# Transformer layer: layernorm, parallel causal attention and sine-modulated feed-forward, residual sum

A Trainium2 kernel in raw Bass for eight cores, and a series of changes to it. Each change is traced through the code, then its result is given.

Each of eight cores handles two sequences, 4096 tokens in sixteen groups of 256, with the bf16 weights kept in SBUF. A slot loop issues one `f1` unit per slot (eight matmuls, a ScalarE sine, a VectorE combine and a relu into an `rb` buffer), and some slots later `f2` turns accumulate W2 products in the four `psO` banks. Layernorm (past the first four tiles), QKV, logits, softmax and weighted sums are placed in chosen slots through `plan` and share the two `psA` banks; `wo_share` adds the attention projection into an open `psO` group. `evict` adds the banks onto the residual in `X`, and `store` writes it out. Order between queues comes from tokens: `mark` raises an engine's semaphore, `Landing` counts 16 per DMA, and `after` puts a wait on a queue unless that queue has already waited for as much.

## The reference

~~~python
import numpy as np
import jax
import jax.numpy as jnp
def _softmax(x, axis=-1):
    return jax.nn.softmax(x, axis=axis)
def _gelu(x):
    return jax.nn.gelu(x, approximate=True)
def _silu(x):
    return jax.nn.silu(x)
def _sigmoid(x):
    return jax.nn.sigmoid(x)
def _layernorm(x, axis=-1, eps=1e-5):
    m = jnp.mean(x, axis=axis, keepdims=True)
    v = jnp.var(x, axis=axis, keepdims=True)
    return (x - m) / jnp.sqrt(v + eps)
def _scatter_add(tgt, idx, src, axis=0):
    return tgt.at[idx].add(src)
def _segment_sum(src, seg, n):
    return jax.ops.segment_sum(src, seg, n)
kernel_name = 'mk_prb_d1_jaxref_1024_3d6b6d'
def setup_inputs(seed: int = 0):
    np.random.seed(seed)
    _w = jnp.asarray
    def _L0_attn_setup():
        import jax, jax.numpy as jnp
        import numpy as np
        D_K = 128
        key = jax.random.key(seed)
        ks = jax.random.split(key, 5)
        B, T, D = (4, 2048, 1024)
        scale = 0.02
        return {'x': jax.random.normal(ks[0], (B, T, D), dtype=jnp.float32), 'Wq': jax.random.normal(ks[1], (D, D_K), dtype=jnp.float32) * scale, 'Wk': jax.random.normal(ks[2], (D, D_K), dtype=jnp.float32) * scale, 'Wv': jax.random.normal(ks[3], (D, D_K), dtype=jnp.float32) * scale, 'Wo': jax.random.normal(ks[4], (D_K, D), dtype=jnp.float32) * scale}
    _L0_attn_in = _L0_attn_setup()
    def _L0_ffn_setup():
        import jax, jax.numpy as jnp
        import numpy as np
        B, S, D_MODEL, D_FF = (4, 2048, 1024, 4096)
        def _quantum_transform(hidden, theta, w_real, w_imag):
            imag = w_imag * jnp.sin(theta + hidden * 0.1)
            quantum_phase = jnp.cos(theta) * w_real + jnp.sin(theta) * w_imag
            return hidden + quantum_phase * imag * 0.1
        key = jax.random.key(seed)
        ks = jax.random.split(key, 8)
        return {'x': jax.random.normal(ks[0], (B, S, D_MODEL), dtype=jnp.float32), 'W1': jax.random.normal(ks[1], (D_MODEL, D_FF), dtype=jnp.float32) * (1.0 / np.sqrt(D_MODEL)), 'b1': jnp.zeros((D_FF,), dtype=jnp.float32), 'quantum_phases': jax.random.normal(ks[2], (D_FF,), dtype=jnp.float32) * (2.0 * np.pi), 'quantum_weights_real': jax.random.normal(ks[3], (D_FF,), dtype=jnp.float32) * 0.1, 'quantum_weights_imag': jax.random.normal(ks[4], (D_FF,), dtype=jnp.float32) * 0.1, 'W2': jax.random.normal(ks[5], (D_FF, D_MODEL), dtype=jnp.float32) * (1.0 / np.sqrt(D_FF)), 'b2': jnp.zeros((D_MODEL,), dtype=jnp.float32)}
    _L0_ffn_in = _L0_ffn_setup()
    _d = {
        "L0_attn_x": _L0_attn_in["x"],
        "L0_attn_Wq": _L0_attn_in["Wq"],
        "L0_attn_Wk": _L0_attn_in["Wk"],
        "L0_attn_Wv": _L0_attn_in["Wv"],
        "L0_attn_Wo": _L0_attn_in["Wo"],
        "L0_ffn_W1": _L0_ffn_in["W1"],
        "L0_ffn_b1": _L0_ffn_in["b1"],
        "L0_ffn_quantum_phases": _L0_ffn_in["quantum_phases"],
        "L0_ffn_quantum_weights_real": _L0_ffn_in["quantum_weights_real"],
        "L0_ffn_quantum_weights_imag": _L0_ffn_in["quantum_weights_imag"],
        "L0_ffn_W2": _L0_ffn_in["W2"],
        "L0_ffn_b2": _L0_ffn_in["b2"],
    }
    _x0 = _d["L0_attn_x"]
    _d["L0_attn_x"] = jax.random.normal(jax.random.fold_in(jax.random.key(seed), 1), (16, 2048, 1024), dtype=_x0.dtype)
    del _x0
    return _d
def reference(L0_attn_x, L0_attn_Wq, L0_attn_Wk, L0_attn_Wv, L0_attn_Wo, L0_ffn_W1, L0_ffn_b1, L0_ffn_quantum_phases, L0_ffn_quantum_weights_real, L0_ffn_quantum_weights_imag, L0_ffn_W2, L0_ffn_b2):
    def _L0_attn_ref(x, Wq, Wk, Wv, Wo):
        import jax, jax.numpy as jnp
        import numpy as np
        D_K = 128
        Q = x @ Wq
        K = x @ Wk
        V = x @ Wv
        d_k = Q.shape[-1]
        logits = jnp.einsum('bqd,bkd->bqk', Q, K) * d_k ** (-0.5)
        T = logits.shape[-1]
        causal = jnp.triu(jnp.ones((T, T), dtype=bool), k=1)
        logits = jnp.where(causal, -jnp.inf, logits)
        attn = jax.nn.softmax(logits, axis=-1)
        out = jnp.einsum('bqk,bkd->bqd', attn, V)
        return out @ Wo
    def _L0_ffn_ref(x, W1, b1, quantum_phases, quantum_weights_real, quantum_weights_imag, W2, b2):
        import jax, jax.numpy as jnp
        import numpy as np
        B, S, D_MODEL, D_FF = (4, 2048, 1024, 4096)
        def _quantum_transform(hidden, theta, w_real, w_imag):
            imag = w_imag * jnp.sin(theta + hidden * 0.1)
            quantum_phase = jnp.cos(theta) * w_real + jnp.sin(theta) * w_imag
            return hidden + quantum_phase * imag * 0.1
        hidden = jnp.einsum('bsd,df->bsf', x, W1) + b1
        q = _quantum_transform(hidden, quantum_phases, quantum_weights_real, quantum_weights_imag)
        act = jax.nn.relu(q)
        return jnp.einsum('bsf,fd->bsd', act, W2) + b2
    x = L0_attn_x
    xn = _layernorm(x, axis=-1)
    x = x + _L0_attn_ref(xn, L0_attn_Wq, L0_attn_Wk, L0_attn_Wv, L0_attn_Wo) + _L0_ffn_ref(xn, L0_ffn_W1, L0_ffn_b1, L0_ffn_quantum_phases, L0_ffn_quantum_weights_real, L0_ffn_quantum_weights_imag, L0_ffn_W2, L0_ffn_b2)
    return x
~~~

## The kernel

This version passes the check below.

~~~python
import math
import numpy as np
import ml_dtypes
from contextlib import ExitStack
import concourse.bass as bass
import concourse.mybir as mybir
from concourse.bass_utils import run_bass_kernel_spmd
F32 = mybir.dt.float32
BF16 = mybir.dt.bfloat16
AF = mybir.ActivationFunctionType
ALU = mybir.AluOpType
AX = mybir.AxisListType
NCORE = 8
T = 2048
D = 1024
DK = 128
DFF = 4096
NSEQ = 2
NTOK = NSEQ * T
NCD = D // 128
NCF = DFF // 128
GT = 256
NG = NTOK // GT
GPS = T // GT
QSCALE = float(DK) ** -0.5
LNEPS = 1e-5
LAG = 5
NRB = 12
XBAR = 3
XBAR_TILE = 5
WARM = 140
RELU_ACT = 16
HEAD = 2
NWIDE = 6
PIECES = (1,) * 20 + (2,) * 6
NPIECE = len(PIECES)
FIRST = [sum(PIECES[:p]) for p in range(NPIECE)]
PIECE_OF = [p for p in range(NPIECE) for _ in range(PIECES[p])]
MAGIC = 1.5 * 2.0 ** 23
PI_HI = 3.140625
PI_LO = math.pi - PI_HI
class Queue:
    def __init__(self, sem):
        self.sem = sem
        self.count = 0
        self.items = []
        self.passed = {}
    def after(self, *tokens):
        for tok in tokens:
            if tok is None:
                continue
            sem, value = tok
            if self.passed.get(sem.name, 0) >= value:
                continue
            self.passed[sem.name] = value
            self.items.append(lambda e, sem=sem, value=value: e.wait_ge(sem, value))
    def do(self, fn):
        self.items.append(fn)
    def mark(self, fn):
        self.count += 1
        self.items.append(lambda e: fn(e).then_inc(self.sem, 1))
        return (self.sem, self.count)
    def run(self, engine):
        for fn in self.items:
            fn(engine)
class Landing:
    def __init__(self, sem):
        self.sem = sem
        self.n = 0
    def start(self, queue, fn):
        self.n += 16
        queue.do(lambda e: fn(e).then_inc(self.sem, 16))
        return (self.sem, self.n)
def build_nc():
    nc = bass.Bass("TRN2", target_bir_lowering=False)
    def dram(name, shape, dt=F32, kind="ExternalInput"):
        return nc.dram_tensor(name, shape, dt, kind=kind).ap()
    x_in = dram("x", [NTOK, D])
    w1 = dram("w1", [D * DFF])
    w2 = dram("w2", [DFF * D])
    wqkv = dram("wqkv", [128, 3 * NCD * DK])
    wo = dram("wo", [DK, D])
    fpar = dram("fpar", [128, 4 * NCF + 8])
    b2rep = dram("b2rep", [128, D])
    maskd = dram("maskd", [128, 128], BF16)
    idn = dram("idn", [128, 128], BF16)
    out = dram("out", [NTOK, D], kind="ExternalOutput")
    with ExitStack() as ctx:
        def sbuf(name, shape, dt=F32):
            return ctx.enter_context(nc.sbuf_tensor(name, shape, dt))
        def psum(name, shape, dt=F32):
            return ctx.enter_context(nc.psum_tensor(name, shape, dt))
        def sem(name):
            return ctx.enter_context(nc.semaphore(name))
        W1_sb = sbuf("W1_sb", [128, NCD * DFF], BF16)
        W2_sb = sbuf("W2_sb", [128, NCF * D], BF16)
        Wqkv_sb = sbuf("Wqkv_sb", [128, 3 * NCD * DK], BF16)
        Wq_sb, Wk_sb, Wv_sb = (Wqkv_sb[:, i * NCD * DK:(i + 1) * NCD * DK]
                               for i in range(3))
        Wo_sb = sbuf("Wo_sb", [128, D], BF16)
        fp_sb = sbuf("fp_sb", [128, 4 * NCF + 8])
        fc_sb = fp_sb[:, 4 * NCF:4 * NCF + 8]
        Rp_sb = sbuf("Rp_sb", [128, NCF])
        ph_sb = sbuf("ph_sb", [128, NCF])
        idn_sb = sbuf("idn_sb", [128, 128], BF16)
        mask_sb = sbuf("mask_sb", [128, 128], BF16)
        X = [sbuf(f"X{i}", [128, D]) for i in range(5)]
        xn_tm = sbuf("xn_tm", [128, D], BF16)
        xn = [sbuf(f"xn{i}", [128, NCD * GT], BF16) for i in range(3)]
        Q_fm = sbuf("Q_fm", [128, GT], BF16)
        K_fm = sbuf("K_fm", [128, T], BF16)
        V_tm = sbuf("V_tm", [128, T], BF16)
        lg = sbuf("lg", [128, T])
        pr = sbuf("pr", [128, T], BF16)
        pT = sbuf("pT", [128, T], BF16)
        diag = sbuf("diag", [128, 128], BF16)
        o_fm = [sbuf(f"o_fm{i}", [128, GT], BF16) for i in range(2)]
        rb = [sbuf(f"rb{i}", [128, GT], BF16) for i in range(NRB)]
        ss = [sbuf(f"ss{i}", [128, GT], BF16) for i in range(2)]
        u2 = [sbuf(f"u2{i}", [128, GT]) for i in range(2)]
        bn = [sbuf(f"bn{i}", [128, 12]) for i in range(2)]
        mv = [sbuf(f"mv{i}", [128, 2]) for i in range(2)]
        rs = [sbuf(f"rs{i}", [128, 2]) for i in range(2)]
        mx = sbuf("mx", [128, 8])
        sm = [sbuf(f"sm{i}", [128, 2]) for i in range(2)]
        psO = [psum(f"psO{i}", [128, 512]) for i in range(4)]
        psW = [psum(f"psW{i}", [128, 512]) for i in range(2)]
        psA = [psum(f"psA{i}", [128, 512]) for i in range(2)]
        pe = Queue(sem("s_pe"))
        dve = Queue(sem("s_dve"))
        act = Queue(sem("s_act"))
        pool = Queue(sem("s_pool"))
        sp = Queue(sem("s_sp"))
        land = lambda name: Landing(sem(name))
        l_const = land("l_const")
        l_idn = land("l_idn")
        l_mask = land("l_mask")
        l_b2 = [land(f"l_b2_{i}") for i in range(5)]
        l_w1 = [land(f"l_w1_{i}") for i in range(NPIECE)]
        l_w2 = [land(f"l_w2_{i}") for i in range(NPIECE)]
        l_wqkv = land("l_wqkv")
        l_xt = land("l_xt")
        l_pt = land("l_pt")
        l_wo = land("l_wo")
        l_x = [land(f"l_x{i}") for i in range(5)]
        l_o = [[land(f"l_o{i}{h}") for h in range(2)] for i in range(5)]
        t_x = {}
        def load_x(tile, buf, *free):
            sp.after(*free)
            t_x[tile] = l_x[buf].start(sp, lambda e: e.dma_start(
                X[buf][:], x_in[tile * 128:(tile + 1) * 128, :]))
        t_const = l_const.start(sp, lambda e: e.dma_start(fp_sb[:], fpar))
        t_idn = l_idn.start(act, lambda e: e.dma_start(idn_sb[:], idn))
        for tile in range(4):
            load_x(tile, tile)
        t_mask = l_mask.start(sp, lambda e: e.dma_start(mask_sb[:], maskd))
        t_w1, t_w2 = {}, {}
        def load_w1(p):
            cols = NCD * PIECES[p] * 128
            src = w1[FIRST[p] * 128 * D:FIRST[p] * 128 * D + 128 * cols].rearrange(
                "(p c) -> p c", p=128)
            dst = W1_sb[:, FIRST[p] * D:FIRST[p] * D + cols]
            t_w1[p] = l_w1[p].start(pool, lambda e: e.dma_start(dst, src))
        def load_w2(p):
            cols = PIECES[p] * D
            src = w2[FIRST[p] * 128 * D:FIRST[p] * 128 * D + 128 * cols].rearrange(
                "(p c) -> p c", p=128)
            dst = W2_sb[:, FIRST[p] * D:FIRST[p] * D + cols]
            t_w2[p] = l_w2[p].start(pool, lambda e: e.dma_start(dst, src))
        def w1_block(c, k):
            p = PIECE_OF[c]
            at = FIRST[p] * D + (k * PIECES[p] + c - FIRST[p]) * 128
            return W1_sb[:, at:at + 128]
        t_ones = dve.mark(lambda e: e.memset(diag[:], 1.0))
        pe.after(t_ones)
        def idle_work(n):
            for _ in range(n):
                pe.do(lambda e: e.matmul(psO[3][:, 0:128], diag[:], diag[:], start=True,
                                         stop=True, skip_group_check=True))
        idle_work(WARM)
        b1c = fp_sb[:, 0:NCF]
        thc = fp_sb[:, NCF:2 * NCF]
        wrc = fp_sb[:, 2 * NCF:3 * NCF]
        wic = fp_sb[:, 3 * NCF:4 * NCF]
        tmp = [lg[:, i * NCF:(i + 1) * NCF] for i in range(6)]
        act.do(lambda e: e.preload_act_table_set("trig_and_small"))
        def angles():
            dve.after(t_const)
            k0 = dve.mark(lambda e: e.tensor_scalar(
                tmp[0], thc, 1.0 / math.pi, MAGIC, ALU.mult, ALU.add))
            dve.after(k0)
            k1 = dve.mark(lambda e: e.tensor_scalar(
                tmp[0], tmp[0], MAGIC, None, ALU.subtract))
            dve.after(k1)
            k2 = dve.mark(lambda e: e.scalar_tensor_tensor(
                tmp[1], tmp[0], -PI_HI, thc, ALU.mult, ALU.add))
            dve.after(k2)
            k3 = dve.mark(lambda e: e.scalar_tensor_tensor(
                tmp[1], tmp[0], -PI_LO, tmp[1], ALU.mult, ALU.add))
            act.after(k3)
            act.do(lambda e: e.activation(tmp[2], tmp[1], AF.Sin))
            t_sc = act.mark(lambda e: e.activation(
                tmp[3], tmp[1], AF.Sin, bias=fc_sb[:, 0:1]))
            return t_sc
        def phases(t_sc):
            dve.after(t_sc)
            k4 = dve.mark(lambda e: e.tensor_tensor(tmp[4], tmp[3], wrc, ALU.mult))
            k5 = dve.mark(lambda e: e.tensor_tensor(tmp[5], tmp[2], wic, ALU.mult))
            dve.after(k5)
            k6 = dve.mark(lambda e: e.tensor_tensor(tmp[4], tmp[4], tmp[5], ALU.add))
            dve.after(k6)
            t_rp = dve.mark(lambda e: e.scalar_tensor_tensor(
                Rp_sb[:], tmp[4], 0.1, wic, ALU.mult, ALU.mult))
            t_ph = dve.mark(lambda e: e.scalar_tensor_tensor(
                ph_sb[:], b1c, 0.1, tmp[1], ALU.mult, ALU.add))
            return t_rp, t_ph
        bank_no = [0]
        bank_free = [None, None]
        def take_bank():
            b = bank_no[0] % 2
            bank_no[0] += 1
            return b, bank_free[b]
        t_xn = {}
        xn_buf = [g % 3 for g in range(NG)]
        t_tm_free = {}
        f1_done = {}
        ln_ix = [0]
        def ln_stats(tile, buf):
            i = ln_ix[0] % 2
            ln_ix[0] += 1
            dve.after(t_x[tile])
            dve.do(lambda e: e.bn_stats(bn[i][:, 0:6], X[buf][:, 0:512]))
            t = dve.mark(lambda e: e.bn_stats(bn[i][:, 6:12], X[buf][:, 512:1024]))
            dve.after(t)
            t = dve.mark(lambda e: e.bn_aggr(mv[i][:], bn[i][:]))
            pool.after(t)
            t = pool.mark(lambda e: e.tensor_scalar(
                rs[i][:, 0:1], mv[i][:, 1:2], LNEPS, None, ALU.add))
            pool.after(t, t_const)
            t = pool.mark(lambda e: e.tensor_tensor(
                rs[i][:, 1:2], rs[i][:, 0:1], fc_sb[:, 1:2], ALU.pow))
            return i, t
        def ln_norm(buf, st, tm, tm_key):
            i, t = st
            dve.after(t, t_tm_free.get(tm_key))
            return dve.mark(lambda e: e.tensor_scalar(
                tm, X[buf][:], mv[i][:, 0:1], rs[i][:, 1:2],
                ALU.subtract, ALU.mult))
        def ln_transpose(tile, tm, tm_key, t_norm, copier):
            g, tt = divmod(tile, 2)
            b, free = take_bank()
            ps = psA[b][:].bitcast(BF16)
            pe.after(t_norm, t_idn, free)
            for k in range(NCD):
                fn = lambda e, k=k: e.transpose(
                    ps[:, k * 128:(k + 1) * 128], tm[:, k * 128:(k + 1) * 128],
                    idn_sb[:])
                if k < NCD - 1:
                    pe.do(fn)
            t = pe.mark(fn)
            t_tm_free[tm_key] = t
            copier.after(t, f1_done[g - 3] if g >= 3 else None)
            dst = xn[xn_buf[g]][:].rearrange("p (k n) -> p k n", k=NCD)[
                :, :, tt * 128:(tt + 1) * 128]
            src = ps.rearrange("p (k n) -> p k n", k=NCD)
            t_xn[g, tt] = bank_free[b] = copier.mark(
                (lambda e: e.copy(dst, src)) if copier is act else
                (lambda e: e.tensor_copy(dst, src)))
        def ln_move(tile, t_norm):
            g, tt = divmod(tile, 2)
            dst = xn[xn_buf[g]][:].rearrange("p (k n) -> p k n", k=NCD)[
                :, :, tt * 128:(tt + 1) * 128]
            sp.after(t_norm, f1_done[g - 3] if g >= 3 else None)
            t_xn[g, tt] = t_tm_free["tm"] = l_xt.start(
                sp, lambda e: e.dma_start_transpose(dst, xn_tm[:]))
        t_q, t_k, t_v = {}, {}, {}
        def qk(g):
            b, free = take_bank()
            xg = xn[xn_buf[g]]
            pe.after(t_xn[g, 0], t_xn[g, 1], t_wqkv, free)
            for col, w in ((0, Wq_sb), (GT, Wk_sb)):
                for k in range(NCD):
                    fn = lambda e, k=k, col=col, w=w: e.matmul(
                        psA[b][:, col:col + GT], w[:, k * DK:(k + 1) * DK],
                        xg[:, k * GT:(k + 1) * GT], start=(k == 0),
                        stop=(k == NCD - 1), skip_group_check=True)
                    if col == 0 or k < NCD - 1:
                        pe.do(fn)
            t = pe.mark(fn)
            pos = (g % GPS) * GT
            act.after(t)
            t_q[g] = act.mark(lambda e: e.activation(
                Q_fm[:], psA[b][:, 0:GT], AF.Copy, scale=QSCALE))
            t_k[g] = bank_free[b] = act.mark(lambda e: e.copy(
                K_fm[:, pos:pos + GT], psA[b][:, GT:2 * GT]))
        def vv(g):
            b, free = take_bank()
            xg = xn[xn_buf[g]]
            pe.after(t_wqkv, free)
            for tt in range(2):
                for k in range(NCD):
                    fn = lambda e, k=k, tt=tt: e.matmul(
                        psA[b][:, tt * 128:(tt + 1) * 128],
                        xg[:, k * GT + tt * 128:k * GT + (tt + 1) * 128],
                        Wv_sb[:, k * DK:(k + 1) * DK], start=(k == 0),
                        stop=(k == NCD - 1), skip_group_check=True)
                    if tt == 0 or k < NCD - 1:
                        pe.do(fn)
            t = pe.mark(fn)
            pos = (g % GPS) * GT
            act.after(t)
            t_v[g] = bank_free[b] = act.mark(lambda e: e.copy(
                V_tm[:, pos:pos + GT], psA[b][:, 0:GT]))
        state = {"exp": None, "pt": None, "pv": None}
        t_max, t_exp, t_diag, t_pt, t_o = {}, {}, {}, {}, {}
        wo_done = {}
        seg_w = lambda J, si: min((J % 16 + 1) * 128 - si * 512, 512)
        n_seg = lambda J: (J % 16) // 4 + 1
        def logits(J, si):
            g, half = divmod(J, 2)
            w = seg_w(J, si)
            last = si == n_seg(J) - 1
            b, free = take_bank()
            pe.after(t_q[g], t_k[g], free)
            t = pe.mark(lambda e: e.matmul(
                psA[b][:, 0:w], Q_fm[:, half * 128:(half + 1) * 128],
                K_fm[:, si * 512:si * 512 + w], start=True, stop=True,
                skip_group_check=True))
            dve.after(t, state["exp"])
            seen = w - 128 if last else w
            if seen:
                t = dve.mark(lambda e: e.tensor_scalar(
                    lg[:, si * 512:si * 512 + seen], psA[b][:, 0:seen], 1.0, None,
                    ALU.mult, ALU.max, accum_out=mx[:, si:si + 1]))
            if last:
                own = lg[:, si * 512 + seen:si * 512 + w]
                top = si + 1 if seen else si
                dve.after(t_mask)
                t = dve.mark(lambda e: e.tensor_tensor(
                    own, psA[b][:, seen:w], mask_sb[:], ALU.add))
                dve.after(t)
                t = dve.mark(lambda e: e.tensor_reduce(
                    mx[:, top:top + 1], own, AX.X, ALU.max))
                dve.after(t)
                t_max[J] = dve.mark(lambda e: e.tensor_reduce(
                    mx[:, 5:6], mx[:, 0:top + 1], AX.X, ALU.max, negate=True))
            bank_free[b] = t
        def expo(J):
            n = (J % 16 + 1) * 128
            act.do(lambda e: e.preload_act_table_set("exp_and_others"))
            act.after(t_max[J], state["pt"])
            state["exp"] = t_exp[J] = act.mark(lambda e: e.activation(
                pr[:, 0:n], lg[:, 0:n], AF.Exp, bias=mx[:, 5:6],
                accum_out=sm[J % 2][:, 0:1]))
            act.do(lambda e: e.preload_act_table_set("trig_and_small"))
            dve.after(t_exp[J])
            t = dve.mark(lambda e: e.reciprocal(sm[J % 2][:, 1:2], sm[J % 2][:, 0:1]))
            if J >= XBAR_TILE:
                dve.after(t)
                state["exp"] = t_diag[J] = dve.mark(lambda e: e.tensor_scalar(
                    pr[:, 0:n], pr[:, 0:n], sm[J % 2][:, 1:2], None, ALU.mult))
                return
            dve.after(t, state["pt"])
            t_diag[J] = dve.mark(lambda e: e.tensor_scalar(
                diag[:], idn_sb[:], sm[J % 2][:, 1:2], None, ALU.mult))
        def probs_move(J):
            n = (J % 16 + 1) * 128
            dst = pT[:, 0:n].rearrange("p (c q) -> p c q", q=128)
            sp.after(t_diag[J], state["pv"])
            state["pt"] = t_pt[J, n_seg(J) - 1] = l_pt.start(
                sp, lambda e: e.dma_start_transpose(dst, pr[:, 0:n]))
        def probs_t(J, si):
            w = seg_w(J, si)
            b, free = take_bank()
            pe.after(t_diag[J], free)
            for c in range(w // 128):
                fn = lambda e, c=c: e.matmul(
                    psA[b][:, c * 128:(c + 1) * 128],
                    pr[:, si * 512 + c * 128:si * 512 + (c + 1) * 128],
                    diag[:], start=True, stop=True, skip_group_check=True)
                if c < w // 128 - 1:
                    pe.do(fn)
            state["pt"] = t = pe.mark(fn)
            act.after(t)
            t_pt[J, si] = bank_free[b] = act.mark(lambda e: e.copy(
                pT[:, si * 512:si * 512 + w], psA[b][:, 0:w]))
        def weighted(J):
            g, half = divmod(J, 2)
            qi = J % 16
            b, free = take_bank()
            pe.after(t_pt[J, n_seg(J) - 1], t_v[g], free)
            for c in range(qi + 1):
                fn = lambda e, c=c: e.matmul(
                    psA[b][:, 0:128], V_tm[:, c * 128:(c + 1) * 128],
                    pT[:, c * 128:(c + 1) * 128], start=(c == 0),
                    stop=(c == qi), skip_group_check=True)
                if c < qi:
                    pe.do(fn)
            state["pv"] = t = pe.mark(fn)
            act.after(t, wo_done[g - 2] if g >= 2 else None)
            t_o[J] = bank_free[b] = act.mark(lambda e: e.copy(
                o_fm[g % 2][:, half * 128:(half + 1) * 128], psA[b][:, 0:128]))
        passes = [(g, a, b) for a, b in ((0, 6), (6, 12), (12, 18), (18, 25), (25, 32))
                  for g in range(2)]
        passes += [(g, 0, NCF) for g in range(2, NG)]
        units = [(0, c) for c in range(HEAD)]
        for c in range(NCF):
            units.append((1, c))
            if c + HEAD < NCF:
                units.append((0, c + HEAD))
        units += [(g, c) for g in range(2, NG) for c in range(NCF)]
        NU = len(units)
        unit_of = {units[u]: u for u in range(NU)}
        turns = [(unit_of[g, c], c == a, c == b - 1, b == NCF)
                 for g, a, b in passes for c in range(a, b)]
        wide = psW + psO
        wide_ss = [ss[0][:], ss[1][:]] + [
            lg[:, 1536 + 128 * i:1664 + 128 * i].bitcast(BF16) for i in range(NWIDE - 2)]
        rb_free = [(i, None) for i in range(NRB)]
        rb_of, rb_ix = {}, {}
        t_sin, t_stt, t_relu = {}, {}, {}
        bank_out = [None] * 4
        res = {}
        t_res = {}
        def f1(u):
            g, c = units[u]
            xg = xn[xn_buf[g]]
            bank = wide[u] if u < NWIDE else psW[u % 2]
            sines = wide_ss[u] if u < NWIDE else ss[u % 2][:]
            old = u - NWIDE if u < NWIDE + 2 else u - 2
            pe.after(t_w1[PIECE_OF[c]], t_xn[g, 0], t_xn[g, 1], t_stt.get(old))
            for k in range(NCD):
                fn = lambda e, k=k: e.matmul(
                    bank[:, 0:GT], w1_block(c, k), xg[:, k * GT:(k + 1) * GT],
                    start=(k == 0), stop=(k == NCD - 1), skip_group_check=True)
                if k < NCD - 1:
                    pe.do(fn)
            t = pe.mark(fn)
            f1_done[g] = t
            act.after(t, t_ph, t_stt.get(old))
            t_sin[u] = act.mark(lambda e: e.activation(
                sines, bank[:, 0:GT], AF.Sin, scale=0.1, bias=ph_sb[:, c:c + 1]))
            if u >= 1:
                relu(u - 1)
            dve.after(t_sin[u], t_rp, t_relu[u - 2] if 2 <= u < RELU_ACT + 2 else None)
            t_stt[u] = dve.mark(lambda e: e.scalar_tensor_tensor(
                u2[u % 2][:], sines, Rp_sb[:, c:c + 1],
                bank[:, 0:GT], ALU.mult, ALU.add))
        def on_act(u):
            return 4 <= u < RELU_ACT and u % 2 == 0
        def relu(u):
            c = units[u][1]
            i, free = rb_free.pop(0)
            rb_of[u] = rb[i]
            if on_act(u):
                act.after(t_stt[u], free)
                t_relu[u] = act.mark(lambda e: e.activation(
                    rb_of[u][:], u2[u % 2][:], AF.Relu, bias=b1c[:, c:c + 1]))
            else:
                dve.after(t_stt[u], free)
                t_relu[u] = dve.mark(lambda e: e.tensor_scalar(
                    rb_of[u][:], u2[u % 2][:], b1c[:, c:c + 1], 0.0,
                    ALU.add, ALU.max))
            rb_ix[u] = i
        def evict(g, i, done, final):
            tt, h = divmod(i, 2)
            xt = X[res[g][tt]]
            dve.after(done, t_res[g][tt] if final else None)
            partial[g, i] = bank_out[i] = dve.mark(lambda e: e.tensor_tensor(
                xt[:, h * 512:(h + 1) * 512], psO[i][:],
                xt[:, h * 512:(h + 1) * 512], ALU.add))
            return bank_out[i]
        def store(g, i, t):
            tt, h = divmod(i, 2)
            buf = res[g][tt]
            tile = 2 * g + tt
            sp.after(t)
            return l_o[buf][h].start(sp, lambda e: e.dma_start(
                out[tile * 128:(tile + 1) * 128, h * 512:(h + 1) * 512],
                X[buf][:, h * 512:(h + 1) * 512]))
        x_free = []
        partial = {}
        def wo_share(g):
            pe.after(t_wo, t_o[2 * g], t_o[2 * g + 1])
            for i in range(4):
                tt, h = divmod(i, 2)
                fn = lambda e, i=i, tt=tt, h=h: e.matmul(
                    psO[i][:], o_fm[g % 2][:, tt * 128:(tt + 1) * 128],
                    Wo_sb[:, h * 512:(h + 1) * 512], start=False,
                    stop=False, skip_group_check=True)
                if i < 3:
                    pe.do(fn)
            wo_done[g] = pe.mark(fn)
        def f2(ns):
            us = [turns[n][0] for n in ns]
            g = units[us[0]][0]
            first, last, final = turns[ns[0]][1], turns[ns[-1]][2], turns[ns[-1]][3]
            for u in us:
                pe.after(t_relu[u], t_w2[PIECE_OF[units[u][1]]])
            for i in range(4):
                tt, h = divmod(i, 2)
                if first:
                    pe.after(bank_out[i] if ns[0] else t_stt.get(2 + i))
                for u in us:
                    c = units[u][1]
                    fn = lambda e, i=i, tt=tt, h=h, u=u, c=c: e.matmul(
                        psO[i][:], rb_of[u][:, tt * 128:(tt + 1) * 128],
                        W2_sb[:, c * D + h * 512:c * D + (h + 1) * 512],
                        start=first and u == us[0], stop=last and u == us[-1],
                        skip_group_check=True)
                    if u == us[-1] and (last or i == 3):
                        done = pe.mark(fn)
                    else:
                        pe.do(fn)
                if last:
                    t = evict(g, i, done, final)
                    if final:
                        t = store(g, i, t)
                        if h == 1:
                            buf = res[g][tt]
                            x_free.append((buf, (
                                (l_o[buf][0].sem, l_o[buf][0].n), t)))
            for u in us:
                rb_free.append((rb_ix[u], done))
            for fn in after_turn.pop(ns[-1], []):
                fn()
        plan = {}
        after_turn = {}
        def at(slot, fn):
            plan.setdefault(slot, []).append(fn)
        ln_state = {}
        def take_x(tile):
            buf, free = x_free.pop(0)
            load_x(tile, buf, *free)
            return buf
        def plan_ln(g):
            base = 32 * (g - 2)
            a, b = 2 * g, 2 * g + 1
            def load(tile):
                ln_state[tile] = 4 if tile == 4 else take_x(tile)
            def stats(tile):
                ln_state[tile] = (ln_state[tile], ln_stats(tile, ln_state[tile]))
            def norm(tile):
                buf, st = ln_state[tile]
                t = ln_norm(buf, st, xn_tm[:], "tm")
                ln_state[tile] = t
                x_free.append((buf, (t,)))
            def trans(tile):
                if tile >= 2 * XBAR:
                    ln_move(tile, ln_state[tile])
                else:
                    ln_transpose(tile, xn_tm[:], "tm", ln_state[tile], dve)
            if a == 4:
                ln_state[a] = 4
            else:
                at(base + 6, lambda: load(a))
            sa, na, lb, ta, sb, nb, tb = {
                2: (21, 22, 23, 25, 30, 31, 33), 3: (12, 13, 15, 30, 20, 33, 34),
            }.get(g, (10, 15, 15, 18, 22, 26, 27))
            at(base + sa, lambda: stats(a))
            at(base + na, lambda: norm(a))
            at(base + lb, lambda: load(b))
            at(base + ta, lambda: trans(a))
            at(base + sb, lambda: stats(b))
            at(base + nb, lambda: norm(b))
            at(base + tb, lambda: trans(b))
        def usual_lag(slot):
            return 9 if slot < 62 else LAG
        lag = {}
        def plan_tile(J, l0, e0, t0, p0):
            for si in range(n_seg(J)):
                at(l0 + si, lambda si=si: logits(J, si))
                if J < XBAR_TILE:
                    at(t0 + 2 * (si // 2), lambda si=si: probs_t(J, si))
            at(e0, lambda: expo(J))
            if J >= XBAR_TILE:
                at(e0 + 1, lambda: probs_move(J))
            at(p0, lambda: weighted(J))
            for slot, less in ((2, 2), (3, 2), (4, 1), (5, 1)):
                lag[e0 + slot] = usual_lag(e0 + slot) - less
        def plan_att(g):
            base = 32 * (g - 1)
            a, b = 2 * g, 2 * g + 1
            q0 = base + (7 if g == 3 else 3)
            at(q0, lambda: qk(g))
            at(q0 + 1, lambda: vv(g))
            for si in range(n_seg(a)):
                at(q0 + 2 + si, lambda si=si: logits(a, si))
                at(base + (16, 18, 20, 21)[si], lambda si=si: logits(b, si))
            at(base + 10, lambda: expo(a))
            at(base + 22, lambda: expo(b))
            at(base + 11, lambda: probs_move(a))
            at(base + 26, lambda: weighted(a))
            at(base + 28, lambda: probs_move(b))
            at(base + 33, lambda: weighted(b))
            few = 2 if a % 16 >= 4 else 3
            for s, e, left in ((12, 14, few), (14, 17, 3), (17, 19, 4),
                               (24, 26, few), (26, 29, 3), (29, 33, 4)):
                for slot in range(base + s, base + e):
                    lag[slot] = left
        def plan_res(g):
            base = 32 * g
            def load(tt):
                res.setdefault(g, []).append(take_x(2 * g + tt))
            for tt in range(2):
                at(base + 16 + 2 * tt, lambda tt=tt: load(tt))
                at(base + 19 + 2 * tt, lambda tt=tt: add_b2(g, tt, t_x[2 * g + tt]))
            at(base + 14, lambda: wo_share(g))
        def add_b2(g, tt, *ready):
            buf = res[g][tt]
            pool.after(*ready)
            t = l_b2[buf].start(pool, lambda e: e.dma_start(
                X[buf][:], b2rep, accum_op=ALU.add))
            t_res.setdefault(g, []).append(t)
        tms = [(xn_tm[:], "tm"), (pr[:, 0:D], "p0"), (pr[:, D:2 * D], "p1"),
               (lg[:, 1024:1536].bitcast(BF16), "lg")]
        sts, norms = {}, {}
        def norm(tile):
            norms[tile] = ln_norm(tile, sts[tile], *tms[tile])
        def stats(tile):
            sts[tile] = ln_stats(tile, tile)
        t_sc = angles()
        pool.after(t_sc)
        for p in range(4):
            load_w1(p)
        stats(0)
        load_w1(4)
        t_rp, t_ph = phases(t_sc)
        stats(1)
        load_w1(5)
        load_w1(6)
        norm(0)
        norm(1)
        ln_transpose(0, *tms[0], norms[0], act)
        idle_work(8)
        ln_transpose(1, *tms[1], norms[1], act)
        idle_work(10)
        stats(2)
        stats(3)
        norm(2)
        norm(3)
        def load_all(*pieces):
            for which, p in pieces:
                (load_w1 if which == 1 else load_w2)(p)
        load_all((2, 0), (2, 1), (2, 2), (2, 3), (2, 4), (2, 5), (1, 7), (1, 8), (1, 9),
                 (1, 10))
        t_wqkv = l_wqkv.start(pool, lambda e: e.dma_start(Wqkv_sb[:], wqkv))
        load_all((1, 11), (2, 6), (2, 7), (1, 12), (2, 8), (2, 9), (2, 10), (2, 11),
                 (1, 13), (1, 14))
        t_wo = l_wo.start(pool, lambda e: e.dma_start(Wo_sb[:], wo))
        load_all((1, 15), (1, 16), (1, 17), (2, 12), (2, 13), (1, 18), (2, 14), (2, 15),
                 (2, 16), (2, 17), (1, 19), (1, 20), (1, 21), (2, 18), (2, 19), (1, 22),
                 (2, 20), (2, 21), (2, 22), (1, 23), (1, 24), (1, 25), (2, 23), (2, 24),
                 (2, 25))
        at(0, lambda: idle_work(8))
        for tile in (2, 3):
            at(1, lambda tile=tile: ln_transpose(tile, *tms[tile], norms[tile], act))
            at(1, lambda: idle_work(16))
        at(16, lambda: load_x(4, 4, t_stt[14]))
        def first_attention():
            state["exp"] = t_rp
            dve.after(t_tm_free["lg"], t_ph)
            state["pt"] = t_tm_free["p1"]
            act.after(t_tm_free["p0"])
        res[0], res[1] = [0, 1], [2, 3]
        turn_of = {p: sum(b - a for _, a, b in passes[:p]) for p in range(11)}
        for g, p in ((0, 6), (1, 7)):
            after_turn[turn_of[p] + 2] = [lambda g=g: wo_share(g)]
            after_turn[turn_of[p + 1] - 1] = [lambda g=g: [
                add_b2(g, tt, partial[g, 2 * tt], partial[g, 2 * tt + 1])
                for tt in range(2)]]
        for g, slot in ((0, 20), (1, 28), (2, 37)):
            at(slot, lambda g=g: qk(g))
            at(slot + 1, lambda g=g: vv(g))
        at(22, first_attention)
        plan_tile(0, 22, 23, 27, 29)
        plan_tile(1, 24, 27, 31, 32)
        plan_tile(2, 33, 34, 38, 39)
        plan_tile(3, 35, 38, 42, 43)
        plan_tile(4, 40, 43, 47, 50)
        plan_tile(5, 48, 54, 58, 62)
        for slot in range(64):
            lag.setdefault(slot, usual_lag(slot))
        for g in range(2, NG):
            plan_ln(g)
        for g in range(2, NG):
            if g >= 3:
                plan_att(g)
            plan_res(g)
        pass_end = [n for n in range(NU) if turns[n][2]]
        end_of = [min(e for e in pass_end if e >= n) for n in range(NU)]
        nxt = 0
        for slot in range(NU + 4):
            if slot < NU:
                f1(slot)
            elif slot == NU:
                relu(NU - 1)
            for fn in plan.pop(slot, []):
                fn()
            while nxt < NU and slot - nxt >= lag.get(slot, LAG):
                end = end_of[nxt]
                ns = [nxt] if nxt < end - 2 else list(range(nxt, end + 1))
                if len(ns) > 1 and slot < end + min(3, lag.get(slot, LAG)):
                    break
                assert all(turns[n][0] < slot for n in ns)
                f2(ns)
                nxt = ns[-1] + 1
        assert nxt == NU and not plan and not after_turn
        for buf in range(5):
            for h in range(2):
                if l_o[buf][h].n:
                    sp.after((l_o[buf][h].sem, l_o[buf][h].n))
        with nc.Block() as block:
            @block.sync
            def _(e):
                sp.run(e)
            @block.gpsimd
            def _(e):
                pool.run(e)
            @block.vector
            def _(e):
                dve.run(e)
            @block.scalar
            def _(e):
                act.run(e)
            @block.tensor
            def _(e):
                pe.run(e)
    return nc
def kernel(L0_attn_x, L0_attn_Wq, L0_attn_Wk, L0_attn_Wv, L0_attn_Wo,
           L0_ffn_W1, L0_ffn_b1, L0_ffn_quantum_phases,
           L0_ffn_quantum_weights_real, L0_ffn_quantum_weights_imag,
           L0_ffn_W2, L0_ffn_b2):
    f32 = lambda a: np.ascontiguousarray(np.asarray(a, dtype=np.float32))
    x = f32(L0_attn_x)
    wq, wk, wv, wo = f32(L0_attn_Wq), f32(L0_attn_Wk), f32(L0_attn_Wv), f32(L0_attn_Wo)
    w1, w2 = f32(L0_ffn_W1), f32(L0_ffn_W2)
    b2 = f32(L0_ffn_b2)
    def by_piece(w, axes):
        return np.concatenate([np.ascontiguousarray(
            w(slice(128 * FIRST[p], 128 * (FIRST[p] + PIECES[p]))).transpose(axes)
        ).reshape(-1) for p in range(NPIECE)])
    w1r = by_piece(lambda f: w1[:, f].reshape(NCD, 128, -1), (1, 0, 2))
    w2r = by_piece(lambda f: w2[f].reshape(-1, 128, D), (1, 0, 2))
    rows = lambda w: w.reshape(NCD, 128, DK).transpose(1, 0, 2).reshape(128, NCD * DK)
    wqkv = np.ascontiguousarray(np.concatenate([rows(wq), rows(wk), rows(wv)], axis=1))
    per_feat = lambda a: f32(a).reshape(NCF, 128).T
    fpar = np.ascontiguousarray(np.concatenate(
        [per_feat(L0_ffn_b1), per_feat(L0_ffn_quantum_phases),
         per_feat(L0_ffn_quantum_weights_real),
         per_feat(L0_ffn_quantum_weights_imag)], axis=1))
    b2rep = np.ascontiguousarray(np.broadcast_to(b2.reshape(1, D), (128, D)))
    maskd = np.where(np.triu(np.ones((128, 128), dtype=bool), k=1),
                     np.float32(-1e9), np.float32(0.0)).astype(ml_dtypes.bfloat16)
    idn = np.eye(128, dtype=ml_dtypes.bfloat16)
    fcst = np.zeros((128, 8), dtype=np.float32)
    fcst[:, 0] = math.pi / 2
    fcst[:, 1] = -0.5
    fpar = np.ascontiguousarray(np.concatenate([fpar, fcst], axis=1))
    nc = build_nc()
    in_maps = []
    for i in range(NCORE):
        xc = np.ascontiguousarray(x[NSEQ * i:NSEQ * (i + 1)].reshape(NTOK, D))
        in_maps.append({
            "x": xc, "w1": w1r, "w2": w2r, "wqkv": wqkv, "wo": wo,
            "fpar": fpar, "b2rep": b2rep, "maskd": maskd, "idn": idn,
        })
    res = run_bass_kernel_spmd(nc, in_maps, core_ids=list(range(NCORE)))
    outs = [r["out"].reshape(NSEQ, T, D) for r in res.results]
    return np.ascontiguousarray(np.concatenate(outs, axis=0))
~~~

## The check

Each version is built for the chip and then run in the instruction-level simulator with its race detector on. The run must end, and the outputs must be finite and agree with the reference within bounds. A version can fail by a data race (a PSUM bank conflict among them), a semaphore race, a deadlock, NaN or inf, wrong values, a read of memory that it has not written, or a refusal by the build. The simulator fills memory that was never written with NaN and refuses most reads of bytes that still belong to an earlier tile.

## Change 1, to the kernel above

This one passes the check and is taken as given; a later change starts from it.

~~~diff
--- before.py
+++ after.py
@@ -321,36 +321,32 @@
             w = seg_w(J, si)
             last = si == n_seg(J) - 1
             b, free = take_bank()
-            pe.after(t_q[g], t_k[g], free)
-            t = pe.mark(lambda e: e.matmul(
+            pe.after(t_q[g], t_k[g], t_mask, t_idn, free)
+            fn = lambda e: e.matmul(
                 psA[b][:, 0:w], Q_fm[:, half * 128:(half + 1) * 128],
-                K_fm[:, si * 512:si * 512 + w], start=True, stop=True,
-                skip_group_check=True))
+                K_fm[:, si * 512:si * 512 + w], start=True, stop=not last,
+                skip_group_check=True)
+            if last:
+                pe.do(fn)
+                fn = lambda e: e.matmul(
+                    psA[b][:, w - 128:w], idn_sb[:], mask_sb[:], start=False,
+                    stop=True, skip_group_check=True)
+            t = pe.mark(fn)
             dve.after(t, state["exp"])
-            seen = w - 128 if last else w
-            if seen:
-                t = dve.mark(lambda e: e.tensor_scalar(
-                    lg[:, si * 512:si * 512 + seen], psA[b][:, 0:seen], 1.0, None,
-                    ALU.mult, ALU.max, accum_out=mx[:, si:si + 1]))
+            t = dve.mark(lambda e: e.tensor_scalar(
+                lg[:, si * 512:si * 512 + w], psA[b][:, 0:w], 1.0, None,
+                ALU.mult, ALU.max, accum_out=mx[:, si:si + 1]))
+            bank_free[b] = t
             if last:
-                own = lg[:, si * 512 + seen:si * 512 + w]
-                top = si + 1 if seen else si
-                dve.after(t_mask)
-                t = dve.mark(lambda e: e.tensor_tensor(
-                    own, psA[b][:, seen:w], mask_sb[:], ALU.add))
-                dve.after(t)
-                t = dve.mark(lambda e: e.tensor_reduce(
-                    mx[:, top:top + 1], own, AX.X, ALU.max))
                 dve.after(t)
                 t_max[J] = dve.mark(lambda e: e.tensor_reduce(
-                    mx[:, 5:6], mx[:, 0:top + 1], AX.X, ALU.max, negate=True))
-            bank_free[b] = t
+                    mx[:, 4:5], mx[:, 0:si + 1], AX.X, ALU.max, negate=True))
         def expo(J):
             n = (J % 16 + 1) * 128
             act.do(lambda e: e.preload_act_table_set("exp_and_others"))
             act.after(t_max[J], state["pt"])
             state["exp"] = t_exp[J] = act.mark(lambda e: e.activation(
-                pr[:, 0:n], lg[:, 0:n], AF.Exp, bias=mx[:, 5:6],
+                pr[:, 0:n], lg[:, 0:n], AF.Exp, bias=mx[:, 4:5],
                 accum_out=sm[J % 2][:, 0:1]))
             act.do(lambda e: e.preload_act_table_set("trig_and_small"))
             dve.after(t_exp[J])
~~~

## Change 2, to the kernel above

~~~diff
--- before.py
+++ after.py
@@ -623,9 +623,9 @@
         pool.after(t_sc)
         for p in range(4):
             load_w1(p)
+        t_rp, t_ph = phases(t_sc)
         stats(0)
         load_w1(4)
-        t_rp, t_ph = phases(t_sc)
         stats(1)
         load_w1(5)
         load_w1(6)
@@ -642,20 +642,20 @@
         def load_all(*pieces):
             for which, p in pieces:
                 (load_w1 if which == 1 else load_w2)(p)
-        load_all((2, 0), (2, 1), (2, 2), (2, 3), (2, 4), (2, 5), (1, 7), (1, 8), (1, 9),
+        load_all((2, 0), (2, 1), (1, 7), (2, 2), (2, 3), (2, 4), (2, 5), (1, 8), (1, 9),
                  (1, 10))
         t_wqkv = l_wqkv.start(pool, lambda e: e.dma_start(Wqkv_sb[:], wqkv))
-        load_all((1, 11), (2, 6), (2, 7), (1, 12), (2, 8), (2, 9), (2, 10), (2, 11),
-                 (1, 13), (1, 14))
+        load_all((1, 11), (1, 12), (2, 6), (2, 7), (1, 13), (2, 8), (2, 9), (1, 14))
         t_wo = l_wo.start(pool, lambda e: e.dma_start(Wo_sb[:], wo))
-        load_all((1, 15), (1, 16), (1, 17), (2, 12), (2, 13), (1, 18), (2, 14), (2, 15),
-                 (2, 16), (2, 17), (1, 19), (1, 20), (1, 21), (2, 18), (2, 19), (1, 22),
-                 (2, 20), (2, 21), (2, 22), (1, 23), (1, 24), (1, 25), (2, 23), (2, 24),
-                 (2, 25))
+        load_all((2, 10), (2, 11), (2, 12), (2, 13), (1, 15), (1, 16), (1, 17), (1, 18),
+                 (1, 19), (1, 20), (2, 14), (2, 15), (2, 16), (2, 17), (1, 21), (2, 18),
+                 (2, 19), (2, 20), (2, 21), (1, 22), (1, 23), (1, 24), (2, 22), (1, 25),
+                 (2, 23), (2, 24), (2, 25))
         at(0, lambda: idle_work(8))
-        for tile in (2, 3):
-            at(1, lambda tile=tile: ln_transpose(tile, *tms[tile], norms[tile], act))
-            at(1, lambda: idle_work(16))
+        at(1, lambda: ln_transpose(2, *tms[2], norms[2], act))
+        at(1, lambda: idle_work(16))
+        at(1, lambda: ln_transpose(3, *tms[3], norms[3], dve))
+        at(1, lambda: idle_work(10))
         at(16, lambda: load_x(4, 4, t_stt[14]))
         def first_attention():
             state["exp"] = t_rp
~~~

The change issues `phases` before the first `ln_stats`, reorders the weight loads, and gives the PSUM copy of tile 3 to VectorE. Two things are to be checked: whether each piece of `W1_sb` and `W2_sb` is still loaded exactly once and awaited by its readers, and whether readers of `xn[1]` and the next user of the `psA` bank wait for VectorE's copy.

`PIECES` has 26 entries. W1 pieces 0 to 6 come from direct `load_w1` calls, and the three `load_all` lists name (1, 7) to (1, 25) once each. They name W2 pieces 0 to 5, then 6 to 9, then 10 to 25. Every piece counts on its own semaphore; `f1` waits on `t_w1[PIECE_OF[c]]` and `f2` on the matching `t_w2`, so the issue order does not matter. `phases` waits on `t_sc`, whose producers `angles` has already queued, and on its own marks, so putting it ahead of `stats(0)` closes no circle.

Tiles 0 to 3 take `psA` banks 0, 1, 0, 1. With `dve` as copier, `t_xn[1, 1]` and `bank_free[1]` both become VectorE's token, in slot 1. The first unit of group 1 is `units[2]`, so `f1(2)` finds that token and waits on it, as does `qk(1)`. `qk(0)` in slot 20 takes bank 0; `vv(0)` in slot 21 takes bank 1 and passes VectorE's token as `free`. Readers and the next bank user are both behind the copy.

Verdict: it passes the check.

Result: the version passed the check.

## Change 3, on top of change 1

This one passes the check and is taken as given; a later change starts from it.

~~~diff
--- before.py
+++ after.py
@@ -26,13 +26,12 @@
 LNEPS = 1e-5
 LAG = 5
 NRB = 12
-XBAR = 3
-XBAR_TILE = 5
+XBAR = 4
 WARM = 140
 RELU_ACT = 16
-HEAD = 2
+HEAD = 5
 NWIDE = 6
-PIECES = (1,) * 20 + (2,) * 6
+PIECES = (1, 1, 1, 1, 1, 1, 2, 2, 2, 2, 2, 4, 4, 4, 4)
 NPIECE = len(PIECES)
 FIRST = [sum(PIECES[:p]) for p in range(NPIECE)]
 PIECE_OF = [p for p in range(NPIECE) for _ in range(PIECES[p])]
@@ -351,7 +350,7 @@
             act.do(lambda e: e.preload_act_table_set("trig_and_small"))
             dve.after(t_exp[J])
             t = dve.mark(lambda e: e.reciprocal(sm[J % 2][:, 1:2], sm[J % 2][:, 0:1]))
-            if J >= XBAR_TILE:
+            if J >= 2 * (XBAR - 1):
                 dve.after(t)
                 state["exp"] = t_diag[J] = dve.mark(lambda e: e.tensor_scalar(
                     pr[:, 0:n], pr[:, 0:n], sm[J % 2][:, 1:2], None, ALU.mult))
@@ -443,7 +442,7 @@
                 u2[u % 2][:], sines, Rp_sb[:, c:c + 1],
                 bank[:, 0:GT], ALU.mult, ALU.add))
         def on_act(u):
-            return 4 <= u < RELU_ACT and u % 2 == 0
+            return 0 <= u < RELU_ACT and u % 2 == 0
         def relu(u):
             c = units[u][1]
             i, free = rb_free.pop(0)
@@ -551,7 +550,7 @@
             else:
                 at(base + 6, lambda: load(a))
             sa, na, lb, ta, sb, nb, tb = {
-                2: (21, 22, 23, 25, 30, 31, 33), 3: (12, 13, 15, 30, 20, 33, 34),
+                2: (21, 22, 23, 25, 30, 31, 33), 3: (12, 13, 15, 30, 20, 31, 33),
             }.get(g, (10, 15, 15, 18, 22, 26, 27))
             at(base + sa, lambda: stats(a))
             at(base + na, lambda: norm(a))
@@ -561,27 +560,23 @@
             at(base + nb, lambda: norm(b))
             at(base + tb, lambda: trans(b))
         def usual_lag(slot):
-            return 9 if slot < 62 else LAG
+            return max(LAG, min(10, 10 - (slot - 36) // 5))
         lag = {}
         def plan_tile(J, l0, e0, t0, p0):
             for si in range(n_seg(J)):
                 at(l0 + si, lambda si=si: logits(J, si))
-                if J < XBAR_TILE:
-                    at(t0 + 2 * (si // 2), lambda si=si: probs_t(J, si))
+                at(t0 + 2 * (si // 2), lambda si=si: probs_t(J, si))
             at(e0, lambda: expo(J))
-            if J >= XBAR_TILE:
-                at(e0 + 1, lambda: probs_move(J))
             at(p0, lambda: weighted(J))
             for slot, less in ((2, 2), (3, 2), (4, 1), (5, 1)):
                 lag[e0 + slot] = usual_lag(e0 + slot) - less
         def plan_att(g):
             base = 32 * (g - 1)
             a, b = 2 * g, 2 * g + 1
-            q0 = base + (7 if g == 3 else 3)
-            at(q0, lambda: qk(g))
-            at(q0 + 1, lambda: vv(g))
+            at(base + 3, lambda: qk(g))
+            at(base + 4, lambda: vv(g))
             for si in range(n_seg(a)):
-                at(q0 + 2 + si, lambda si=si: logits(a, si))
+                at(base + 5 + si, lambda si=si: logits(a, si))
                 at(base + (16, 18, 20, 21)[si], lambda si=si: logits(b, si))
             at(base + 10, lambda: expo(a))
             at(base + 22, lambda: expo(b))
@@ -629,30 +624,26 @@
         norm(1)
         ln_transpose(0, *tms[0], norms[0], act)
         idle_work(8)
-        ln_transpose(1, *tms[1], norms[1], act)
+        ln_transpose(1, *tms[1], norms[1], dve)
         idle_work(10)
         stats(2)
+        load_w2(0)
         stats(3)
         norm(2)
         norm(3)
-        def load_all(*pieces):
-            for which, p in pieces:
-                (load_w1 if which == 1 else load_w2)(p)
-        load_all((2, 0), (2, 1), (2, 2), (2, 3), (2, 4), (2, 5), (1, 7), (1, 8), (1, 9),
-                 (1, 10))
+        for p in (7, -1, -2, -3, -4, 8, 9):
+            load_w1(p) if p > 0 else load_w2(-p)
         t_wqkv = l_wqkv.start(pool, lambda e: e.dma_start(Wqkv_sb[:], wqkv))
-        load_all((1, 11), (2, 6), (2, 7), (1, 12), (2, 8), (2, 9), (2, 10), (2, 11),
-                 (1, 13), (1, 14))
+        for p in (-5, -6, 10, -7, 11):
+            load_w1(p) if p > 0 else load_w2(-p)
         t_wo = l_wo.start(pool, lambda e: e.dma_start(Wo_sb[:], wo))
-        load_all((1, 15), (1, 16), (1, 17), (2, 12), (2, 13), (1, 18), (2, 14), (2, 15),
-                 (2, 16), (2, 17), (1, 19), (1, 20), (1, 21), (2, 18), (2, 19), (1, 22),
-                 (2, 20), (2, 21), (2, 22), (1, 23), (1, 24), (1, 25), (2, 23), (2, 24),
-                 (2, 25))
-        at(0, lambda: idle_work(8))
-        for tile in (2, 3):
-            at(1, lambda tile=tile: ln_transpose(tile, *tms[tile], norms[tile], act))
-            at(1, lambda: idle_work(16))
-        at(16, lambda: load_x(4, 4, t_stt[14]))
+        for p in (-8, -9, -10, 12, -11, 13, -12, 14, -13, -14):
+            load_w1(p) if p > 0 else load_w2(-p)
+        for slot in range(1, HEAD):
+            at(slot, lambda: idle_work(8))
+        at(2, lambda: ln_transpose(2, *tms[2], norms[2], act))
+        at(3, lambda: ln_transpose(3, *tms[3], norms[3], act))
+        at(13, lambda: load_x(4, 4, t_stt[10]))
         def first_attention():
             state["exp"] = t_rp
             dve.after(t_tm_free["lg"], t_ph)
@@ -680,7 +671,7 @@
         for g in range(2, NG):
             plan_ln(g)
         for g in range(2, NG):
-            if g >= 3:
+            if g >= XBAR - 1:
                 plan_att(g)
             plan_res(g)
         pass_end = [n for n in range(NU) if turns[n][2]]
~~~

## Change 4, to the kernel above

~~~diff
--- before.py
+++ after.py
@@ -633,9 +633,10 @@
         norm(1)
         ln_transpose(0, *tms[0], norms[0], act)
         idle_work(8)
-        ln_transpose(1, *tms[1], norms[1], act)
+        ln_transpose(1, *tms[1], norms[1], dve)
         idle_work(10)
         stats(2)
+        load_w2(0)
         stats(3)
         norm(2)
         norm(3)
~~~

The change gives the PSUM copy of tile 1 to VectorE and adds a `load_w2(0)` call between `stats(2)` and `stats(3)`. Two things are to be checked: whether readers of `xn[0]` and the next user of the `psA` bank wait for VectorE's copy, and whether all DMA writes to the first piece of `W2_sb` are ordered against one another.

Tile 1 takes `psA` bank 1. With `dve` as copier, `t_xn[0, 1]` and `bank_free[1]` become VectorE's token. `f1` and `qk(0)` pass `t_xn[0, 1]` to `pe.after`. Bank 1 is next taken by tile 3, whose `pe.after(t_norm, t_idn, free)` waits on `norms[3]`, a VectorE mark later than the copy. Readers and the next bank user are ordered.

The new `load_w2(0)` starts a Pool DMA into `W2_sb[:, 0:1024]` and takes `l_w2[0]` to 16. The first list of `load_all` still begins with `(2, 0)`, so the same call runs again on the same destination and takes the count to 32. Between the two the Pool queue holds only the work of `stats(3)`, whose waits name VectorE, Pool and `t_const`; nothing waits for `l_w2[0]` to reach 16. The Trainium skill's DMA page states that two DMAs through one queue and engine need not complete their writes in order. Both copies carry the same bytes and `t_w2[0]` ends at 32, so a chip's data would not suffer, but the two writes of `W2_sb` race.

Verdict: it fails with a data race.

Result: the version failed with a data race.

~~~text
RaceCondition: Single-core race (core 0)
WRITE(W2_sb) without proper synchronization with prior op WRITE(W2_sb) that updates l_w2_0 to 16, but this WRITE only waited on l_w2_0 >= 0. Both are SDMA packets (numbered per (queue, engine) ring, over the whole run, in the order their producers registered them): prior is packets on SWDGE queue 0 (qPoolDynamic) engines 0,1,2,3,4,5,6,7,8,9,10,11,12,13,14,15 (#7 on engine 0); current is packets on SWDGE queue 0 (qPoolDynamic) engines 0,1,2,3,4,5,6,7,8,9,10,11,12,13,14,15 (#8 on engine 0): same ring (engine 0), but no packet from #7 up to (not including) #8 carries DMB or WB, and a bit on the l [cut]
[cut]
~~~

## Change 5, on top of change 3

~~~diff
--- before.py
+++ after.py
@@ -395,8 +395,8 @@
             act.after(t, wo_done[g - 2] if g >= 2 else None)
             t_o[J] = bank_free[b] = act.mark(lambda e: e.copy(
                 o_fm[g % 2][:, half * 128:(half + 1) * 128], psA[b][:, 0:128]))
-        passes = [(g, a, b) for a, b in ((0, 6), (6, 12), (12, 18), (18, 25), (25, 32))
-                  for g in range(2)]
+        passes = [(0, 0, 5), (1, 0, 5), (0, 5, 10), (1, 5, 10), (0, 10, 17),
+                  (1, 10, 17), (0, 17, 25), (1, 17, 25), (0, 25, 32), (1, 25, 32)]
         passes += [(g, 0, NCF) for g in range(2, NG)]
         units = [(0, c) for c in range(HEAD)]
         for c in range(NCF):
@@ -437,7 +437,7 @@
                 sines, bank[:, 0:GT], AF.Sin, scale=0.1, bias=ph_sb[:, c:c + 1]))
             if u >= 1:
                 relu(u - 1)
-            dve.after(t_sin[u], t_rp, t_relu[u - 2] if 2 <= u < RELU_ACT + 2 else None)
+            dve.after(t_sin[u], t_rp, t_relu[u - 2] if on_act(u - 2) else None)
             t_stt[u] = dve.mark(lambda e: e.scalar_tensor_tensor(
                 u2[u % 2][:], sines, Rp_sb[:, c:c + 1],
                 bank[:, 0:GT], ALU.mult, ALU.add))
~~~

The change redraws the ten passes and makes the VectorE write of `u2` wait on `t_relu[u - 2]` only when `on_act(u - 2)` holds. Two things are to be checked: whether every `relu(u - 2)` read of `u2[u % 2]` is ordered before that write, on either engine, and whether the new pass bounds keep every turn behind its units and `wo_share` inside an open `psO` group.

`on_act` holds for even units below 16, so `relu(1)` runs on VectorE, in `f1(2)`, and reads `u2[1]`. `f1(3)` writes `u2[1]` again on VectorE. Its wait list is `t_sin[3]`, `t_rp` and, because `on_act(1)` is false, `None`. `t_sin[3]` comes from ScalarE behind a matmul, `t_ph` and `t_stt.get(-3)`, which is `None`; none of these follows `relu(1)`. `relu(2)` goes to ScalarE, so its wait on `t_stt[2]` is not on the VectorE queue. The newest VectorE completion awaited there is `t_stt[1]`, the wait ahead of `relu(1)` itself. The Trainium skill's VectorE page says that the flush between two ops is no data fence, so queue order gives no wait. For even u from 2 to 16, `t_relu[u - 2]` is awaited and the reuse is ordered.

The new passes hold: turns 47 to 49 reach unit 53 in slot 54, and `wo_share` follows turns 36 and 44, inside 34 to 41 and 42 to 49. The overwrite of `u2[1]` in `f1(3)` stays unordered against the read in `relu(1)`.

Verdict: it fails with a data race.

Result: the version failed with a data race.

~~~text
RaceCondition: Single-core race (core 0)
WRITE(u21) without proper synchronization with prior op READ(u21) which is DVE instruction #30, but this WRITE is only synchronized with DVE instructions through #29.
Prior Instruction I-705 : DVE TensorScalarPtr out=[dt.bfloat16@rb1_set:[[256, 128], [1, 256]]] in=[dt.float32@u21_set:[[256, 128], [1, 256]], dt.float32@fp_sb_set+1:[[136, 128], [1, 1]], 0] op0=AluOpType.add reverse0=False op1=AluOpType.max reverse1=False apply_transpose=False is_tensor_scalar_addr=False is_scalar_tensor_tensor=False is_tensor_tensor_scan=False negate_second_output=False  update:S[s_dve]++1
[cut]
~~~
